# A change to a kernel

A Trainium2 kernel in Tile for eight cores. Each change is traced through the code before it is run; then its result is given, and at the end why.

## The inputs

From the reference program:

~~~python
kernel_name = 'mk_flamingo_gated_d1_seqx_r8_c419df'
~~~

The reference program's inputs, by name, type and shape, before any split over the cores:

~~~text
x: bfloat16 [8, 256, 128]
ctx_1024: bfloat16 [8, 512, 128]
g_xattn: bfloat16 [1]
g_ffn: bfloat16 [1]
L0_xattn_ln_gamma: bfloat16 [128]
L0_xattn_ln_beta: bfloat16 [128]
L0_xattn_w_q: bfloat16 [128, 1024]
L0_xattn_w_kv: bfloat16 [128, 2048]
L0_xattn_w_out: bfloat16 [1024, 128]
L0_xattn_b_out: bfloat16 [128]
L0_xattn_gate: bfloat16 [1]
L0_ffn_gate_w: bfloat16 [128, 8]
L0_ffn_w1: bfloat16 [8, 128, 512]
L0_ffn_w2: bfloat16 [8, 512, 128]
~~~

## The kernel

This version passes the check below.

~~~python
import math
from concourse import bass, mybir
from concourse.libnrt import PhysicalAddress, get_dma_mask_from_physical, logical_to_physical_core_id
_AX = ("core_a", "core_b", "hbm")
F32 = mybir.dt.float32
BF = mybir.dt.bfloat16
I32 = mybir.dt.int32
ACT = mybir.ActivationFunctionType
ALU = mybir.AluOpType
ENG = mybir.EngineType
X = mybir.AxisListType.X
def input_shard_spec():
    return {"x": (_AX, None, None), "ctx_1024": (_AX, None, None)}
def kernel(tc, ins, outs):
    nc = tc.nc
    out = outs[0]
    V, S, G, T = nc.vector, nc.scalar, nc.gpsimd, nc.tensor
    NP = 8
    CAP = 160.0
    EPS = 1e-5
    with (
        tc.manual_schedule(engines={ENG.PE, ENG.Activation, ENG.DVE}),
        tc.sbuf_pool(name="const", bufs=1) as cp,
        tc.sbuf_pool(name="work", bufs=3) as wp,
        tc.psum_pool(name="ps_j", bufs=3) as psj,
    ):
        S.preload_act_table_set("natural_log_exp_and_others")
        x_sb = cp.tile([128, 2, 128], BF, name="x_sb")
        ctx_sb = cp.tile([128, 4, 128], BF, name="ctx_sb")
        wqa = cp.tile([128, 256], BF, name="wqa")
        wqb = cp.tile([128, 768], BF, name="wqb")
        wka = cp.tile([128, 256], BF, name="wka")
        wkb = cp.tile([128, 768], BF, name="wkb")
        wv = cp.tile([128, 1024], BF, name="wv")
        wo = cp.tile([128, 8, 128], BF, name="wo")
        w1 = cp.tile([128, 8, 512], BF, name="w1")
        w2 = cp.tile([128, 8, 4, 128], BF, name="w2")
        gw = cp.tile([128, 8], BF, name="gw")
        gb = cp.tile([128, 2], BF, name="gb")
        brow = cp.tile([1, 128], BF, name="brow")
        bcol = cp.tile([128, 1], BF, name="bcol")
        gta = cp.tile([128, 2], BF, name="gta")
        gtf = cp.tile([128, 1], BF, name="gtf")
        nc.sync.dma_start(out=x_sb[:], in_=ins["x"][0].rearrange("(p q) d -> p q d", q=2))
        nc.scalar.dma_start(out=ctx_sb[:], in_=ins["ctx_1024"][0].rearrange("(p k) d -> p k d", k=4))
        nc.sync.dma_start(out=wka[:], in_=ins["L0_xattn_w_kv"][:, 0:256])
        nc.scalar.dma_start(out=gb[:, 0:1], in_=ins["L0_xattn_ln_gamma"][:].unsqueeze(1))
        nc.sync.dma_start(out=gb[:, 1:2], in_=ins["L0_xattn_ln_beta"][:].unsqueeze(1))
        nc.sync.dma_start(out=wqa[:], in_=ins["L0_xattn_w_q"][:, 0:256])
        nc.sync.dma_start(out=wv[:], in_=ins["L0_xattn_w_kv"][:, 1024:2048])
        nc.sync.dma_start(out=wkb[:], in_=ins["L0_xattn_w_kv"][:, 256:1024])
        nc.sync.dma_start(out=wqb[:], in_=ins["L0_xattn_w_q"][:, 256:1024])
        nc.sync.dma_start(out=wo[:], in_=ins["L0_xattn_w_out"].rearrange("(c p) d -> p c d", p=128))
        nc.sync.dma_start(out=bcol[:], in_=ins["L0_xattn_b_out"][:].unsqueeze(1))
        nc.sync.dma_start(out=w1[:], in_=ins["L0_ffn_w1"].rearrange("e d f -> d e f"))
        nc.sync.dma_start(out=w2[:], in_=ins["L0_ffn_w2"].rearrange("e (p c) d -> p e c d", c=4))
        ident = cp.tile([128, 128], BF, name="ident")
        tri_i = cp.tile([128, 128], BF, name="tri_i")
        tri_s = cp.tile([128, 128], BF, name="tri_s")
        ones = cp.tile([128, 256], BF, name="ones")
        onef = cp.tile([128, 1], F32, name="onef")
        gg = cp.tile([128, 18], BF, name="gg")
        warm = cp.tile([128, 512], BF, name="warm")
        wgt = cp.tile([128, 2, 8], F32, name="wgt")
        eps1 = cp.tile([128, 1], F32, name="eps1")
        eps2 = cp.tile([128, 1], F32, name="eps2")
        every = cp.tile([128, 8, 256], BF, name="every")
        allc = cp.tile([1, 8, 8], BF, name="allc")
        rmask = cp.tile([1, 8, 128], BF, name="rmask")
        vaug = cp.tile([128, 4, 16, 66], BF, name="vaug")
        V.memset(ones[:], 1.0)
        V.memset(warm[:], 0.0)
        V.memset(eps1[:], EPS)
        V.memset(eps2[:], EPS * EPS)
        V.memset(onef[:], 1.0)
        V.memset(vaug[:, :, :, 64:65], 1.0)
        V.memset(gg[:, 8:9], 1.0 / 128)
        V.memset(gg[:, 17:18], 0.0)
        G.dma_start(out=gta[:, 0:1], in_=ins["g_xattn"][:].partition_broadcast(128))
        G.dma_start(out=gta[:, 1:2], in_=ins["L0_xattn_gate"][:].partition_broadcast(128))
        G.affine_select(out=ident[:], in_=ones[:, 0:128], compare_op=ALU.is_equal, fill=0.0, base=0, pattern=[[-1, 128]], channel_multiplier=1)
        G.dma_start(out=brow[:], in_=ins["L0_xattn_b_out"][:].unsqueeze(0))
        G.dma_start(out=gw[:], in_=ins["L0_ffn_gate_w"][:, :])
        G.dma_start(out=gtf[:], in_=ins["g_ffn"][:].partition_broadcast(128))
        pid = nc.partition_id()
        tabd = nc.inline_tensor(_rank_table(), name="rank_table")
        G.dma_start(out=rmask[:], in_=tabd[bass.ds(pid, 1), :].rearrange("a (r e) -> a r e", e=128))
        def warmup(n, cols=512):
            d = psj.tile([128, 512], F32, name="wu", tag="pj")
            for i in range(n):
                T.matmul(d[:, 0:cols], ones[:, 0:128], warm[:, 0:cols], start=True, stop=True)
        warmup(5)
        ctxT = cp.tile([128, 512], BF, name="ctxT")
        tp = psj.tile([128, 4, 128], BF, name="tp", tag="pj")
        for k in range(4):
            T.transpose(tp[:, k, :], ctx_sb[:, k, :], ident[:])
        st = cp.tile([128, 2, 6], F32, name="st")
        mv = cp.tile([128, 2, 2], F32, name="mv")
        r1 = cp.tile([128, 2], F32, name="r1")
        xh = cp.tile([128, 2, 128], BF, name="xh")
        xc = cp.tile([128, 2, 128], BF, name="xc")
        for q in range(2):
            V.bn_stats(st[:, q, :], x_sb[:, q, :])
        for q in range(2):
            V.bn_aggr(mv[:, q, :], st[:, q, :])
        S.activation(r1[:], mv[:, :, 1], ACT.Ln, bias=eps2[:], scale=1.0 + EPS)
        S.activation(r1[:], r1[:], ACT.Exp, scale=-0.5)
        S.copy(ctxT[:], tp[:].rearrange("p a b -> p (a b)"))
        gbf = cp.tile([128, 2], F32, name="gbf")
        for q in range(2):
            V.tensor_scalar(xh[:, q, :], x_sb[:, q, :], mv[:, q, 0:1], r1[:, q:q + 1], op0=ALU.subtract, op1=ALU.mult)
        V.tensor_copy(gbf[:], gb[:])
        for q in range(2):
            G.tensor_scalar(xc[:, q, :], x_sb[:, q, :], mv[:, q, 0:1], None, op0=ALU.subtract)
        tga = cp.tile([128, 2], F32, name="tga")
        tgf = cp.tile([128, 1], F32, name="tgf")
        gx = cp.tile([128, 1], F32, name="gx")
        def tanh(dst, src):
            S.activation(dst[:], src[:], ACT.Exp, scale=2.0)
            S.activation(dst[:], dst[:], ACT.Ln, bias=onef[:])
            S.activation(dst[:], dst[:], ACT.Exp, scale=-1.0)
            G.tensor_scalar(dst[:], dst[:], -2.0, 1.0, op0=ALU.mult, op1=ALU.add)
        tanh(tga, gta)
        G.tensor_tensor(gx[:], tga[:, 0:1], tga[:, 1:2], op=ALU.mult)
        G.affine_select(out=tri_i[:], in_=ones[:, 0:128], compare_op=ALU.is_ge, fill=0.0, base=0, pattern=[[1, 128]], channel_multiplier=-1)
        G.affine_select(out=tri_s[:], in_=ones[:, 0:128], compare_op=ALU.is_gt, fill=0.0, base=0, pattern=[[1, 128]], channel_multiplier=-1)
        G.iota(wgt[:], pattern=[[0, 2], [-1, 8]], base=8, channel_multiplier=0, allow_small_or_imprecise_dtypes=True)
        G.memset(allc[:], 0.0)
        wsa = cp.tile([128, 8, 64], F32, name="wsa")
        wsb = cp.tile([128, 8, 32], F32, name="wsb")
        woc = cp.tile([128, 8, 128], BF, name="woc")
        G.tensor_tensor(wsa[:], wo[:, :, 0:64], wo[:, :, 64:128], op=ALU.add)
        a, b, n = wsa, wsb, 32
        while n >= 1:
            G.tensor_tensor(b[:, :, 0:n], a[:, :, 0:n], a[:, :, n:2 * n], op=ALU.add)
            a, b, n = b, a, n // 2
        G.tensor_scalar(a[:, :, 0:1], a[:, :, 0:1], 1.0 / 128, None, op0=ALU.mult)
        G.tensor_tensor(woc[:], wo[:], a[:, :, 0:1].to_broadcast([128, 8, 128]), op=ALU.subtract)
        G.memset(every[:], 0.0)
        xT = cp.tile([128, 256], BF, name="xT")
        qT = cp.tile([128, NP, 256], BF, name="qT")
        kT = cp.tile([128, NP, 512], BF, name="kT")
        recall = cp.tile([128, NP, 2, 2, 1], F32, name="recall")
        aTall = cp.tile([128, NP, 2, 128], BF, name="aTall")
        x2 = cp.tile([128, 2, 128], F32, name="x2")
        xcT = cp.tile([128, 256], BF, name="xcT")
        xr = cp.tile([128, 256], BF, name="xr")
        bh = cp.tile([1, 18], BF, name="bh")
        bc = cp.tile([1, 128], BF, name="bc")
        woT = cp.tile([128, 8, 128], BF, name="woT")
        wgg = cp.tile([128, 8, 18], BF, name="wgg")
        pts, pvs, ats = {}, {}, {}
        def proj_k(p, ev=None):
            a = psj.tile([128, 512], F32, name="kq", tag="pj")
            w = wka[:, p * 128:(p + 1) * 128] if p < 2 else wkb[:, (p - 2) * 128:(p - 1) * 128]
            T.matmul(a[:], w, ctxT[:], start=True, stop=True)
            (ev or V.tensor_copy)(kT[:, p, :], a[:])
        def proj_q(p, n=2, ev=None):
            b = psj.tile([128, n, 256], F32, name="qq", tag="pj")
            for i in range(n):
                r = p + i
                w = wqa[:, r * 128:(r + 1) * 128] if r < 2 else wqb[:, (r - 2) * 128:(r - 1) * 128]
                T.matmul(b[:, i], w, xT[:], start=True, stop=True)
            (ev or V.tensor_copy)(qT[:, p:p + n, :], b[:])
        def proj_v(j, kk):
            a = psj.tile([128, 2, 4, 64], F32, name="vv", tag="pj")
            for i in range(2):
                k = kk * 2 + i
                T.matmul(a[:, i], ctxT[:, k * 128:(k + 1) * 128], wv[:, j * 256:j * 256 + 256], start=True, stop=True)
            V.tensor_scalar(vaug[:, kk * 2:kk * 2 + 2, j * 4:j * 4 + 4, 0:64], a[:], gx[:], None, op0=ALU.mult)
        with (
            tc.psum_pool(name="ps_s", bufs=2) as pss,
            tc.psum_pool(name="ps_o", bufs=1) as pso,
        ):
            opT = pso.tile([128, 256], F32, name="opT", tag="op")
            def smm(p, kh):
                sc = pss.tile([128, 2, 2, 256], F32, name="sc", tag="sc")
                for i in range(2):
                    kc = kh * 2 + i
                    for h in range(2):
                        T.matmul(sc[:, h, i, :], kT[h * 64:h * 64 + 64, p, kc * 128:(kc + 1) * 128], qT[h * 64:h * 64 + 64, p, :], start=True, stop=True)
                pts[p, kh] = sc
            def sexp(p, kh):
                pt = wp.tile([128, 2, 2, 256], BF, name="pt", tag="pt", bufs=5)
                S.activation(pt[:], pts[p, kh][:], ACT.Exp, scale=0.125)
                pts[p, kh] = pt
            def pvmm(p, kh):
                if kh == 0:
                    pvs[p] = psj.tile([128, 2, 2, 65], F32, name="pv", tag="pj")
                pv, pt = pvs[p], pts[p, kh]
                for i in range(2):
                    kc = kh * 2 + i
                    for h in range(2):
                        for q in range(2):
                            first = kh == 0 and i == 0 and h == 0 and q == 0
                            T.matmul(pv[:, q, h, :], pt[:, h, i, q * 128:(q + 1) * 128], vaug[:, kc, 2 * p + h, 0:65], start=first, stop=(kc == 3), skip_group_check=True)
            def norm(p):
                pv = pvs[p]
                V.reciprocal(recall[:, p], pv[:, :, :, 64:65])
                at = wp.tile([128, 2, 2, 64], BF, name="at", tag="at")
                V.tensor_tensor(at[:], pv[:, :, :, 0:64], recall[:, p].to_broadcast([128, 2, 2, 64]), op=ALU.mult)
                ats[p] = at
            def outp(p, copy=True):
                at = ats[p]
                ta = psj.tile([128, 2, 128], BF, name="ta", tag="pj")
                for q in range(2):
                    T.transpose(ta[:, q, :], at[:, q, :, :].rearrange("p h d -> p (h d)"), ident[:])
                if copy:
                    V.tensor_copy(aTall[:, p], ta[:])
                ats[p] = ta
            def outT(p):
                if p == 0:
                    T.matmul(opT[:], bc[:], ones[0:1, :], start=True, stop=False, skip_group_check=True)
                    for q in range(2):
                        T.matmul(opT[:, q * 128:(q + 1) * 128], xc[:, q, :], ident[:], start=False, stop=False, skip_group_check=True)
                T.matmul(opT[:], woc[:, p, :], aTall[:, p].rearrange("p a b -> p (a b)"), start=False, stop=(p == NP - 1), skip_group_check=True)
            def logits(lg, p):
                for q in range(2):
                    if p < 0:
                        T.matmul(lg[:, q, :], ones[0:1, 0:128], bh[:], start=(q == 0), stop=False, skip_group_check=True)
                        T.matmul(lg[:, q, :], xr[:, q * 128:(q + 1) * 128], gg[:], start=False, stop=False, skip_group_check=True)
                    else:
                        T.matmul(lg[:, q, :], aTall[:, p, q, :], wgg[:, p, :], start=False, stop=(p == NP - 1), skip_group_check=True)
            warmup(1)
            tx = psj.tile([128, 2, 128], BF, name="tx", tag="pj")
            for q in range(2):
                T.transpose(tx[:, q, :], xh[:, q, :], ident[:])
            V.tensor_scalar(xT[:], tx[:].rearrange("p a b -> p (a b)"), gbf[:, 0:1], gbf[:, 1:2], op0=ALU.mult, op1=ALU.add)
            proj_k(0, S.copy)
            txr = pss.tile([128, 2, 128], BF, name="txr", tag="sc")
            for q in range(2):
                T.transpose(txr[:, q, :], x_sb[:, q, :], ident[:])
            S.copy(xr[:], txr[:].rearrange("p a b -> p (a b)"))
            proj_q(0, 1)
            proj_k(1, None)
            smm(0, 0)
            sexp(0, 0)
            proj_v(0, 0)
            proj_q(1, 1)
            smm(0, 1)
            sexp(0, 1)
            proj_v(0, 1)
            proj_k(2)
            bf = cp.tile([1, 128], F32, name="bf")
            bg = cp.tile([1, 9], F32, name="bg")
            def small():
                bs = cp.tile([1, 1], F32, name="bs")
                V.tensor_scalar(bf[:], brow[:], gx[0:1, :], 0.0, op0=ALU.mult, op1=ALU.add, accum_out=bs[:])
                G.tensor_scalar(bs[:], bs[:], 1.0 / 128, None, op0=ALU.mult)
                G.tensor_scalar(bc[:], bf[:], bs[:], None, op0=ALU.subtract)
            def small2():
                gf = cp.tile([128, 8], F32, name="gf")
                gm = psj.tile([128, 8], F32, name="gm", tag="pj")
                T.matmul(gm[:], ones[:, 0:128], gw[:], start=True, stop=True)
                V.scalar_tensor_tensor(gf[:], gm[:], -1.0 / 128, gw[:], op0=ALU.mult, op1=ALU.add)
                G.tensor_copy(gg[:, 0:8], gf[:])
                G.tensor_tensor(gg[:, 9:17], gf[:], gg[:, 0:8], op=ALU.subtract)
            def small3():
                gm = psj.tile([1, 9], F32, name="gm", tag="pj")
                T.matmul(gm[:], bcol[:], gg[:, 0:9], start=True, stop=False)
                T.matmul(gm[:], bcol[:], gg[:, 9:18], start=False, stop=True)
                V.tensor_scalar(bg[:], gm[:], gx[0:1, :], None, op0=ALU.mult)
                G.tensor_copy(bh[:, 0:9], bg[:])
                G.tensor_tensor(bh[:, 9:18], bg[:], bh[:, 0:9], op=ALU.subtract)
            def wot(i):
                tw = psj.tile([128, 4, 128], BF, name="tw", tag="pj")
                for c in range(4):
                    T.transpose(tw[:, c, :], wo[:, i * 4 + c, :], ident[:])
                S.copy(woT[:, i * 4:i * 4 + 4, :], tw[:])
            def wog():
                wp_ = psj.tile([128, 8, 18], F32, name="wp_", tag="pj")
                for c in range(8):
                    T.matmul(wp_[:, c, :], woT[:, c, :], gg[:], start=(c == 0), stop=True, skip_group_check=True)
                wf = cp.tile([128, 8, 9], F32, name="wf")
                V.tensor_reduce(wf[:], wp_[:].rearrange("p c (h e) -> p c e h", h=2), axis=X, op=ALU.add)
                G.tensor_copy(wgg[:, :, 0:9], wf[:])
                G.tensor_tensor(wgg[:, :, 9:18], wf[:], wgg[:, :, 0:9], op=ALU.subtract)
            before = {p: [lambda p=p: proj_k(p + 2)] for p in range(1, 6)}
            after = {
                0: [small, lambda: proj_v(1, 0), lambda: proj_q(3, 1, S.copy)],
                1: [lambda: proj_v(1, 1), lambda: proj_q(4, 2, S.copy)],
                2: [small2, lambda: proj_v(2, 0)],
                3: [lambda: proj_v(2, 1), lambda: proj_q(6, 2, S.copy)],
                4: [lambda: proj_v(3, 0), lambda: outT(0), lambda: outT(1), lambda: wot(0)],
                5: [lambda: proj_v(3, 1), lambda: outT(2), lambda: outT(3), lambda: wot(1), small3],
                6: [lambda: outT(4), lambda: outT(5), wog, lambda: tanh(tgf, gtf)],
            }
            for p in range(NP - 1):
                smm(p + 1, 0)
                sexp(p + 1, 0)
                smm(p + 1, 1)
                if p == 0:
                    proj_q(2, 1, S.copy)
                sexp(p + 1, 1)
                if p > 0:
                    outp(p - 1)
                for f in before.get(p, []):
                    f()
                pvmm(p, 0)
                pvmm(p, 1)
                norm(p)
                for f in after.get(p, []):
                    f()
            p = NP - 1
            pvmm(p, 0)
            outp(p - 1)
            pvmm(p, 1)
            lg = psj.tile([128, 2, 18], F32, name="lg", tag="pj")
            wz = psj.tile([128, 512], F32, name="wz", tag="pj")
            def fill(n, cols):
                for i in range(n):
                    T.matmul(wz[:, 0:cols], ones[:, 0:128], warm[:, 0:cols], start=True, stop=True)
            g1 = cp.tile([128, NP * 4], F32, name="g1")
            g2 = cp.tile([128, NP * 4], F32, name="g2")
            good = cp.tile([128, 1], F32, name="good")
            ngood = cp.tile([1, 1], I32, name="ngood")
            rcf = recall[:].rearrange("p a b c d -> p (a b c d)")
            pv = pvs[p]
            V.reciprocal(recall[:, p], pv[:, :, :, 64:65])
            tas, tz = [], []
            for q in range(2):
                at = wp.tile([128, 2, 64], BF, name="at", tag="at")
                V.tensor_tensor(at[:], pv[:, q, :, 0:64], recall[:, p, q].to_broadcast([128, 2, 64]), op=ALU.mult)
                tas.append(at)
                if q == 0:
                    V.tensor_scalar(g1[:], rcf, 1e-30, None, op0=ALU.is_ge)
            V.scalar_tensor_tensor(g2[:], rcf, 1e30, g1[:], op0=ALU.is_le, op1=ALU.mult, accum_out=good[:])
            fill(1, 256)
            outT(p - 1)
            fill(1, 256)
            logits(lg, -1)
            for q in range(2):
                ta = pss.tile([128, 128], BF, name="ta", tag="sc")
                T.transpose(ta[:], tas[q][:].rearrange("p h d -> p (h d)"), ident[:])
                tz.append(ta)
                logits(lg, q)
            gp = psj.tile([1, 1], F32, name="gp", tag="pj")
            T.matmul(gp[:], good[:], onef[:], start=True, stop=True)
            for q in range(2):
                V.tensor_copy(aTall[:, p, q], tz[q][:])
            S.copy(ngood[:], gp[:])
            fill(1, 256)
            logits(lg, 2)
            logits(lg, 3)
            outT(p)
            S.copy(xcT[:], opT[:])
            for i in range(4, NP):
                logits(lg, i)
            fill(1, 128)
            flag = nc.values_load(ngood[:], min_val=0, max_val=128 * NP * 4, skip_runtime_bounds_check_because="the value is only compared, never used as an address")
            with tc.If(flag < 128 * NP * 4):
                _exact_attention(tc, nc, cp, pss, psj, NP, qT, kT, vaug, ident, aTall)
                logits(lg, -1)
                for p in range(NP):
                    outT(p)
                    logits(lg, p)
                S.copy(xcT[:], opT[:])
        with (
            tc.psum_pool(name="ps_h", bufs=3) as psh,
            tc.psum_pool(name="ps_y", bufs=2) as psy,
        ):
            st2 = cp.tile([128, 2, 6], F32, name="st2")
            mv2 = cp.tile([128, 2, 2], F32, name="mv2")
            r2 = cp.tile([128, 2], F32, name="r2")
            lv = cp.tile([128, 2], F32, name="lv")
            lgs = cp.tile([128, 2, 9], F32, name="lgs")
            mx = cp.tile([128, 2, 1], F32, name="mx")
            ls = cp.tile([128, 2, 8], F32, name="ls")
            eq = cp.tile([128, 2, 8], F32, name="eq")
            m2 = cp.tile([128, 2, 1], F32, name="m2")
            oh = cp.tile([128, 2, 8], BF, name="oh")
            ohf = cp.tile([128, 2, 8], F32, name="ohf")
            ohw = cp.tile([128, 2, 8], F32, name="ohw")
            cnt = cp.tile([1, 8], BF, name="cnt")
            pe = cp.tile([128, 2, 8], F32, name="pe")
            pr = cp.tile([128, 2], F32, name="pr")
            rt = cp.tile([128, 2], F32, name="rt")
            rs = cp.tile([128, 2], F32, name="rs")
            lw = cp.tile([128, 2], F32, name="lw")
            ps_ = cp.tile([128, 2, 8], F32, name="ps_")
            pos = cp.tile([128, 2, 1], F32, name="pos")
            wt = cp.tile([128, 2], F32, name="wt")
            yacc = cp.tile([128, 2, 128], F32, name="yacc")
            y = cp.tile([128, 2, 128], BF, name="y")
            NS = 16
            hbs, yps, yts = {}, {}, {}
            def ffn1(s, dve=False):
                q, e = divmod(s, 8)
                h = psh.tile([128, 4, 128], F32, name="h", tag="h")
                for c in range(4):
                    T.matmul(h[:, c, :], w1[:, e, c::4], xcT[:, q * 128:(q + 1) * 128], start=True, stop=True)
                hb = wp.tile([128, 4, 128], BF, name="hb", tag="hb", bufs=6)
                if dve:
                    V.tensor_scalar_max(hb[:], h[:], 0.0)
                else:
                    S.activation(hb[:], h[:], ACT.Relu)
                hbs[s] = hb
            def ffn2(s):
                e = s % 8
                if s < 8 and s % 4 == 0:
                    yt = psy.tile([128, 4, 128], F32, name="yp", tag="yp")
                    for i in range(4):
                        yps[s + i] = yt[:, i, :]
                    yts[s // 4] = yt
                elif s in (8, 9, 12, 14):
                    yps[s] = psj.tile([128, 128], F32, name="yj", tag="pj")[:]
                elif s >= 8:
                    yps[s] = psy.tile([128, 128], F32, name="yp", tag="yp")[:]
                for c in range(4):
                    T.matmul(yps[s], hbs[s][:, c, :], w2[:, e, c, :], start=(c == 0 and (s >= 8 or s % 4 == 0)), stop=(c == 3), skip_group_check=True)
            def comb4(t):
                z = wp.tile([128, 4, 128], F32, name="z", tag="z", bufs=2)
                V.tensor_tensor(z[:], yts[t][:], ohf[:, 0, t * 4:t * 4 + 4].unsqueeze(2).to_broadcast([128, 4, 128]), op=ALU.mult)
                G.tensor_tensor(z[:, 0:2], z[:, 0:2], z[:, 2:4], op=ALU.add)
                if t == 0:
                    G.tensor_tensor(yacc[:, 0, :], z[:, 0], z[:, 1], op=ALU.add)
                else:
                    G.tensor_tensor(z[:, 0], z[:, 0], z[:, 1], op=ALU.add)
                    G.tensor_tensor(yacc[:, 0, :], z[:, 0], yacc[:, 0, :], op=ALU.add)
            def comb(s):
                e = s - 8
                dst = y[:, 1, :] if s == NS - 1 else yacc[:, 1, :]
                src = x2[:, 1, :] if s == 8 else yacc[:, 1, :]
                V.scalar_tensor_tensor(dst, yps[s], ohw[:, 1, e:e + 1], src, op0=ALU.mult, op1=ALU.add)
            ffn1(0)
            tx2 = psj.tile([128, 2, 128], BF, name="tx2", tag="pj")
            for q in range(2):
                T.transpose(tx2[:, q, :], xcT[:, q * 128:(q + 1) * 128], ident[:])
            V.tensor_reduce(lgs[:], lg[:].rearrange("p q (h e) -> p q e h", h=2), axis=X, op=ALU.add)
            V.reduce_max(mx[:], lgs[:, :, 0:8], axis=X)
            V.tensor_tensor(ls[:], lgs[:, :, 0:8], mx[:].to_broadcast([128, 2, 8]), op=ALU.subtract)
            V.scalar_tensor_tensor(eq[:], ls[:], 0.0, wgt[:], op0=ALU.is_ge, op1=ALU.mult)
            V.bn_stats(st2[:, 0, :], tx2[:, 0, :])
            V.reduce_max(m2[:], eq[:], axis=X)
            V.bn_stats(st2[:, 1, :], tx2[:, 1, :])
            V.tensor_tensor(oh[:], wgt[:], m2[:].to_broadcast([128, 2, 8]), op=ALU.is_equal)
            V.bn_aggr(mv2[:, 0, :], st2[:, 0, :])
            V.tensor_tensor(ohf[:], wgt[:], m2[:].to_broadcast([128, 2, 8]), op=ALU.is_equal)
            V.bn_aggr(mv2[:, 1, :], st2[:, 1, :])
            ffn1(1)
            ffn1(2)
            ffn2(0)
            cn = psj.tile([128, 8], F32, name="cn", tag="pj")
            for q in range(2):
                T.matmul(cn[:], ones[:, 0:128], oh[:, q, :], start=(q == 0), stop=(q == 1))
            V.tensor_copy(cnt[:], cn[0:1, :])
            for q in range(2):
                V.tensor_scalar(x2[:, q, :], tx2[:, q, :], lgs[:, q, 8:9], None, op0=ALU.add)
            with tc.collective(replica_groups=[list(range(8))], shared_outs=[allc[:]], sems=1) as cc:
                inc = cc.remote_dma_broadcast_einops(allc[:], cnt[:], remote_sem=cc.sems[0], repeat="R p c -> S p R c")
                cc.wait_inc(cc.sems[0], inc, acquire=[allc[:]])
            ffn1(3)
            ffn2(1)
            ffn1(4)
            ffn2(2)
            S.activation(lv[:], mv2[:, :, 1], ACT.Ln, bias=eps1[:])
            S.activation(r2[:], lv[:], ACT.Exp, scale=-0.5)
            G.tensor_scalar(rt[:], r2[:], tgf[:], None, op0=ALU.mult)
            ffn1(5, True)
            cu = psj.tile([128, 2, 8], F32, name="cu", tag="pj")
            for q in range(2):
                T.matmul(cu[:, q, :], tri_i[:], oh[:, q, :], start=(q == 0), stop=False, skip_group_check=True)
                T.matmul(cu[:, q, :], tri_i[:] if q == 1 else tri_s[:], oh[:, 1 - q, :], start=False, stop=False, skip_group_check=True)
            for q in range(2):
                S.activation(pe[:, q, :], ls[:, q, :], ACT.Exp, scale=r2[:, q:q + 1], accum_out=pr[:, q:q + 1])
            ffn2(3)
            comb4(0)
            V.reciprocal(rs[:], pr[:])
            V.tensor_tensor(lw[:], rs[:], rt[:], op=ALU.mult)
            for s in range(6, NS):
                ffn1(s)
                ffn2(s - 2)
                if s == 6:
                    for r in range(8):
                        T.matmul(cu[:], rmask[:, r, :], allc[:, r, :].unsqueeze(1).to_broadcast([1, 2, 8]), start=False, stop=(r == 7), skip_group_check=True)
                    V.tensor_mul(ps_[:], cu[:], ohf[:])
                    V.reduce_sum(pos[:], ps_[:], axis=X)
                    V.scalar_tensor_tensor(wt[:], pos[:, :, 0], CAP, lw[:], op0=ALU.is_le, op1=ALU.mult)
                    V.tensor_tensor(ohw[:], ohf[:], wt[:].unsqueeze(2).to_broadcast([128, 2, 8]), op=ALU.mult)
                if s == 9:
                    comb4(1)
                if s >= 10:
                    comb(s - 2)
                if s == 13:
                    V.scalar_tensor_tensor(y[:, 0, :], yacc[:, 0, :], wt[:, 0:1], x2[:, 0, :], op0=ALU.mult, op1=ALU.add)
            for s in range(NS - 2, NS):
                ffn2(s)
                comb(s)
        with tc.collective(replica_groups=[list(range(8))], shared_outs=[every[:]], sems=1) as cc:
            for arm in tc.SwitchCoreId([mybir.EngineType.Pool], n=128):
                r = arm.logical % 8
                dst = logical_to_physical_core_id(arm.logical - r)
                pa = PhysicalAddress.from_phys(dst)
                mask = get_dma_mask_from_physical(int(arm) % 128, dst)
                for q in range(2):
                    cc.remote_dma(every[:, r, q * 128:(q + 1) * 128], y[:, q, :], remote_sem=cc.sems[0], pid=pa.pnc, routing_id=pa.rid, dma_engine_mask=mask)
                if r == 0:
                    total = 0
                    for rr in range(8):
                        src = logical_to_physical_core_id(arm.logical + rr)
                        total += 2 * bin(get_dma_mask_from_physical(src, dst)).count("1")
                    cc.wait_inc(cc.sems[0], total, acquire=[every[:]])
        nc.sync.dma_start(out=out[:, :, :].rearrange("r (p q) d -> p r (q d)", q=2), in_=every[:])
def _exact_attention(tc, nc, cp, pss, psj, NP, qT, kT, vaug, ident, aTall):
    V, S, T = nc.vector, nc.scalar, nc.tensor
    kp = cp.tile([128, 512], BF, name="f_kp")
    qp = cp.tile([128, 256], BF, name="f_qp")
    vp = cp.tile([128, 4, 2, 66], BF, name="f_vp")
    at = cp.tile([128, 2, 2, 64], BF, name="f_at")
    mx = cp.tile([128, 1], F32, name="f_mx")
    rl = cp.tile([128, 1], F32, name="f_rl")
    pf = cp.tile([128, 4, 128], BF, name="f_pf")
    pT = cp.tile([128, 4, 128], BF, name="f_pT")
    with tc.For_i(0, NP) as i:
        V.tensor_copy(kp[:], kT[:, bass.ds(i, 1), :].rearrange("p a b -> p (a b)"))
        V.tensor_copy(qp[:], qT[:, bass.ds(i, 1), :].rearrange("p a b -> p (a b)"))
        V.tensor_copy(vp[:, :, :, 0:65], vaug[:, :, bass.ds(i * 2, 2), 0:65])
        for q in range(2):
            for h in range(2):
                hs = slice(h * 64, h * 64 + 64)
                sc = pss.tile([128, 512], F32, name="f_sc", tag="sc")
                T.matmul(sc[:], qp[hs, q * 128:(q + 1) * 128], kp[hs, :], start=True, stop=True)
                V.reduce_max(mx[:], sc[:], axis=X)
                V.tensor_scalar_mul(mx[:], mx[:], -0.125)
                S.activation(pf[:].rearrange("p a b -> p (a b)"), sc[:], ACT.Exp, bias=mx[:], scale=0.125)
                tp = pss.tile([128, 4, 128], BF, name="f_tp", tag="sc")
                for k in range(4):
                    T.transpose(tp[:, k, :], pf[:, k, :], ident[:])
                V.tensor_copy(pT[:], tp[:])
                pv = pss.tile([128, 65], F32, name="f_pv", tag="sc")
                for k in range(4):
                    T.matmul(pv[:], pT[:, k, :], vp[:, k, h, 0:65], start=(k == 0), stop=(k == 3))
                V.reciprocal(rl[:], pv[:, 64:65])
                V.tensor_scalar(at[:, q, h, :], pv[:, 0:64], rl[:], None, op0=ALU.mult)
        ta = pss.tile([128, 2, 128], BF, name="f_ta", tag="sc")
        for q in range(2):
            T.transpose(ta[:, q, :], at[:, q, :, :].rearrange("p h d -> p (h d)"), ident[:])
        V.tensor_copy(aTall[:, bass.ds(i, 1), :, :].rearrange("p a b c -> p (a b) c"), ta[:])
def _rank_table():
    import ml_dtypes
    import numpy as np
    t = np.zeros((8, 1024), ml_dtypes.bfloat16)
    for r in range(8):
        t[r, : r * 128] = 1.0
    return t
~~~

## The check

Each version is built for the chip and then run in the instruction-level simulator with its race detector on. The run must end, and the outputs must be finite and agree with the reference within bounds. A version can fail by a data race, a semaphore race, a deadlock, NaN or inf, wrong values, a read of memory that it has not written, or a refusal by the build. The simulator fills memory that was never written with NaN and refuses most reads of bytes that still belong to an earlier tile. Tile gives a tile its slot at its first write; tiles of one tag take their slots in the order in which the code first writes them, while other ready work may be reordered; a deadlock over slots is found when the kernel is built.

## Change 1, to the kernel above

~~~diff
--- before.py
+++ after.py
@@ -55,8 +55,7 @@
         nc.sync.dma_start(out=w1[:], in_=ins["L0_ffn_w1"].rearrange("e d f -> d e f"))
         nc.sync.dma_start(out=w2[:], in_=ins["L0_ffn_w2"].rearrange("e (p c) d -> p e c d", c=4))
         ident = cp.tile([128, 128], BF, name="ident")
-        tri_i = cp.tile([128, 128], BF, name="tri_i")
-        tri_s = cp.tile([128, 128], BF, name="tri_s")
+        tri = cp.tile([128, 128], BF, name="tri")
         ones = cp.tile([128, 256], BF, name="ones")
         onef = cp.tile([128, 1], F32, name="onef")
         gg = cp.tile([128, 18], BF, name="gg")
@@ -122,8 +121,9 @@
             G.tensor_scalar(dst[:], dst[:], -2.0, 1.0, op0=ALU.mult, op1=ALU.add)
         tanh(tga, gta)
         G.tensor_tensor(gx[:], tga[:, 0:1], tga[:, 1:2], op=ALU.mult)
-        G.affine_select(out=tri_i[:], in_=ones[:, 0:128], compare_op=ALU.is_ge, fill=0.0, base=0, pattern=[[1, 128]], channel_multiplier=-1)
-        G.affine_select(out=tri_s[:], in_=ones[:, 0:128], compare_op=ALU.is_gt, fill=0.0, base=0, pattern=[[1, 128]], channel_multiplier=-1)
+        for q in range(2):
+            ks = slice(q * 64, q * 64 + 64)
+            G.affine_select(out=tri[ks].rearrange("p (a b) -> p a b", a=2), in_=ones[ks, 0:128].rearrange("p (a b) -> p a b", a=2), compare_op=ALU.is_ge, fill=0.0, base=-q, pattern=[[1, 2], [2, 64]], channel_multiplier=-2)
         G.iota(wgt[:], pattern=[[0, 2], [-1, 8]], base=8, channel_multiplier=0, allow_small_or_imprecise_dtypes=True)
         G.memset(allc[:], 0.0)
         wsa = cp.tile([128, 8, 64], F32, name="wsa")
@@ -212,7 +212,7 @@
                 if p == 0:
                     T.matmul(opT[:], bc[:], ones[0:1, :], start=True, stop=False, skip_group_check=True)
                     for q in range(2):
-                        T.matmul(opT[:, q * 128:(q + 1) * 128], xc[:, q, :], ident[:], start=False, stop=False, skip_group_check=True)
+                        T.matmul(opT[:].rearrange("p (h q j) -> p q h j", h=2, q=2)[:, q], xc[:, q, :], ident[:].rearrange("p (h j) -> p h j", h=2), start=False, stop=False, skip_group_check=True)
                 T.matmul(opT[:], woc[:, p, :], aTall[:, p].rearrange("p a b -> p (a b)"), start=False, stop=(p == NP - 1), skip_group_check=True)
             def logits(lg, p):
                 for q in range(2):
@@ -225,12 +225,12 @@
             tx = psj.tile([128, 2, 128], BF, name="tx", tag="pj")
             for q in range(2):
                 T.transpose(tx[:, q, :], xh[:, q, :], ident[:])
-            V.tensor_scalar(xT[:], tx[:].rearrange("p a b -> p (a b)"), gbf[:, 0:1], gbf[:, 1:2], op0=ALU.mult, op1=ALU.add)
+            V.tensor_scalar(xT[:].rearrange("p (h q j) -> p q h j", h=2, q=2), tx[:].rearrange("p q (h j) -> p q h j", h=2), gbf[:, 0:1], gbf[:, 1:2], op0=ALU.mult, op1=ALU.add)
             proj_k(0, S.copy)
             txr = pss.tile([128, 2, 128], BF, name="txr", tag="sc")
             for q in range(2):
                 T.transpose(txr[:, q, :], x_sb[:, q, :], ident[:])
-            S.copy(xr[:], txr[:].rearrange("p a b -> p (a b)"))
+            S.copy(xr[:].rearrange("p (h q j) -> p q h j", h=2, q=2), txr[:].rearrange("p q (h j) -> p q h j", h=2))
             proj_q(0, 1)
             proj_k(1, None)
             smm(0, 0)
@@ -459,8 +459,8 @@
             ffn1(5, True)
             cu = psj.tile([128, 2, 8], F32, name="cu", tag="pj")
             for q in range(2):
-                T.matmul(cu[:, q, :], tri_i[:], oh[:, q, :], start=(q == 0), stop=False, skip_group_check=True)
-                T.matmul(cu[:, q, :], tri_i[:] if q == 1 else tri_s[:], oh[:, 1 - q, :], start=False, stop=False, skip_group_check=True)
+                T.matmul(cu[:, q, :], tri[:], oh[:, q, :], start=(q == 0), stop=False, skip_group_check=True)
+            T.matmul(cu[:, 1, :], ones[:, 0:128], oh[:, 0, :], start=False, stop=False, skip_group_check=True)
             for q in range(2):
                 S.activation(pe[:, q, :], ls[:, q, :], ACT.Exp, scale=r2[:, q:q + 1], accum_out=pr[:, q:q + 1])
             ffn2(3)
@@ -486,21 +486,23 @@
             for s in range(NS - 2, NS):
                 ffn2(s)
                 comb(s)
-        with tc.collective(replica_groups=[list(range(8))], shared_outs=[every[:]], sems=1) as cc:
-            for arm in tc.SwitchCoreId([mybir.EngineType.Pool], n=128):
-                r = arm.logical % 8
-                dst = logical_to_physical_core_id(arm.logical - r)
-                pa = PhysicalAddress.from_phys(dst)
-                mask = get_dma_mask_from_physical(int(arm) % 128, dst)
-                for q in range(2):
-                    cc.remote_dma(every[:, r, q * 128:(q + 1) * 128], y[:, q, :], remote_sem=cc.sems[0], pid=pa.pnc, routing_id=pa.rid, dma_engine_mask=mask)
-                if r == 0:
-                    total = 0
-                    for rr in range(8):
-                        src = logical_to_physical_core_id(arm.logical + rr)
-                        total += 2 * bin(get_dma_mask_from_physical(src, dst)).count("1")
-                    cc.wait_inc(cc.sems[0], total, acquire=[every[:]])
-        nc.sync.dma_start(out=out[:, :, :].rearrange("r (p q) d -> p r (q d)", q=2), in_=every[:])
+        for hf in range(2):
+            hs = slice(hf * 64, hf * 64 + 64)
+            with tc.collective(replica_groups=[list(range(8))], shared_outs=[every[hs]], sems=1) as cc:
+                for arm in tc.SwitchCoreId([mybir.EngineType.Pool], n=128):
+                    r = arm.logical % 8
+                    dst = logical_to_physical_core_id(arm.logical - r)
+                    pa = PhysicalAddress.from_phys(dst)
+                    mask = get_dma_mask_from_physical(int(arm) % 128, dst)
+                    for q in range(2):
+                        cc.remote_dma(every[hs, r, q * 128:(q + 1) * 128], y[q * 64:q * 64 + 64, hf, :], remote_sem=cc.sems[0], pid=pa.pnc, routing_id=pa.rid, dma_engine_mask=mask)
+                    if r == 0:
+                        total = 0
+                        for rr in range(8):
+                            src = logical_to_physical_core_id(arm.logical + rr)
+                            total += 2 * bin(get_dma_mask_from_physical(src, dst)).count("1")
+                        cc.wait_inc(cc.sems[0], total, acquire=[every[hs]])
+            nc.sync.dma_start(out=out[:, hf * 128:(hf + 1) * 128, :].rearrange("r (p q) d -> p r (q d)", q=2), in_=every[hs])
 def _exact_attention(tc, nc, cp, pss, psj, NP, qT, kT, vaug, ident, aTall):
     V, S, T = nc.vector, nc.scalar, nc.tensor
     kp = cp.tile([128, 512], BF, name="f_kp")
~~~

### Trace

1. Hunks in order.
 - Tiles: `tri_i` and `tri_s` go, one `tri` [128,128] BF comes; `cp` shrinks.
 - Pool: two `affine_select` calls write `tri[0:64]` and `tri[64:128]`.
 - `outT(0)`: the residual matmuls write a strided view of `opT`, with a viewed `ident`.
 - `xT` and `xr`: evacuations with permuted columns.
 - `cu`: two `tri` matmuls plus one with `ones`.
 - Tail: one gather becomes two, each over 64 partitions of `every`, each with its own collective, `cc.sems[0]`, wait and output DMA.

2. Column meaning. `x_sb` holds token 2p+q at (p,q). `xT[:].rearrange("p (h q j) -> p q h j", h=2, q=2)` takes `tx` split as p = h*64+j, so column h*128+q*64+j holds token 2(h*64+j)+q = 128h+2j+q. First: q=0, h=0, j=0 gives column 0, token 0. Middle: q=1, h=0, j=5 gives column 69, token 11. Last: column 255, token 255. Source and destination views are both [128,2,2,64], and every column is written once. Three free dimensions on DVE match the width of the existing `vaug` write. `xr` gets the same mapping through `S.copy`; PSUM is only read there, SBUF is written, so the PSUM narrow-write rule does not apply.

3. Does the residual land on the same columns? `opT[...][:, q]` is [128,2,64] at columns h*128+q*64+j, and the moving operand `ident` is viewed as (h j), so its column p = h*64+j selects `xc[p, q, :]`. Token 128h+2j+q goes to the matching column. `opT` is 256 fp32, 1 KiB, inside one bank. The earlier `bc` matmul with `start=True` set every column's bit, so both strided writes add, as the Trainium skill's PSUM page states for a write without the first flag. The attention terms come from `aTall`, whose columns follow `qT`, hence `xT`. They agree.

4. Do the other consumers mix orders? `logits` uses `xr[:, q*128:(q+1)*128]` and `aTall[:, p, q, :]`: both are now block q = half h. `tx2` transposes `xcT` by the same 128-column blocks. `lgs`, `oh`, `ohf`, `ls`, `x2`, `wt`, `yps` and `y` are all indexed by that block. The old meaning of index 1 (odd tokens) appears only in `cu` and the tail, both changed. `_exact_attention` works in column blocks of `qp` and writes `aTall` by block, so the fallback agrees too.

5. The triangle. For q, partition offset c and column (a,b), the value is -q - 2c + a + 2b. With c counted from the slice start, row q*64+c is token 2c+q and column a*64+b is token 2b+a, so the test is token(row) <= token(column). q=0, c=0: all 128 columns one. q=1, c=0: value a+2b-1, so only column 0 (token 0) is zero. q=1, c=63: value a+2b-127, so only column 127 remains. This is right for a slice-relative channel index. An absolute index would give q=1 values 128 lower, at most -2, and rows 64..127 all zero. The printed lines do not define the index, and the Trainium skill does not say for this instruction. The choice `base=-q` is consistent only with the relative reading. It remains an open risk of wrong capacity positions, visible only if a token crosses `CAP`.

6. Operand legality there: output and input both start at partition 64 on 64 partitions, in SBUF, on Pool. Output view [64,2,64] matches pattern counts 2 and 64. `ones` is memset by DVE beforehand. Both halves of `tri` are written long before `cu`, and Tile tracks the accesses.

7. `cu` accumulation. q=0 writes `cu[:,0,:]` with start, clearing the bank's bits; q=1 writes `cu[:,1,:]` onto clear bits and overwrites. Then `ones` times `oh[:,0,:]` adds the whole count of the first half to the second. At s == 6, eight `rmask` matmuls add earlier ranks' counts to both, the last with stop. Position of a token in half 1 = count of half 0 + inclusive count within half 1. This equals the old inclusive count by token. No column is read before being written, since both were overwritten first.

8. Tail mapping. For hf, q: `every[hs, r, q*128:...]` receives `y[q*64:q*64+64, hf, :]`, both [64,128]. Destination partition hf*64+j, field q, holds token 128hf+2j+q. The output slice `out[:, hf*128:(hf+1)*128, :]` with (p q), p=64, reads partition hf*64+j, field q, as row 128hf+2j+q. First: hf=0, j=0, q=0, row 0. Last: hf=1, j=63, q=1, row 255. The (q d) merge has strides 128 and 1 and merges. Partition changes between source and destination are made through dim 0 only, as the DMA page requires.

9. Wait counts. Each collective has two remote DMAs per rank, and `total` adds 2 × popcount per sender inside the hf loop, reset by `total = 0`. If the engine count of a transfer followed its 64 partitions rather than the mask, would this differ? 64 divides by 16, 8, 4, 2 and 1, so a power-of-two mask still gives each engine a share. The mask helper is not printed, yet the count is formed exactly as before per DMA.

10. Cross-collective ordering. Non-root cores do not wait in the first gather, so a fast core enters the second while the root still waits on the first. Can second-gather increments satisfy the first wait? Each `with tc.collective(... sems=1)` asks for a semaphore; whether the number is reused is not printed. The collectives' ready signals, which peers wait for, stand between a core's entry and remote writes into it; a reuse on the root would have to follow the root's wait. Could ready signals of the two gathers be confused with one another? The first broadcast synchronised all cores, this pair does not, so that is the new exposure; the builder's bookkeeping is unseen.

11. Deadlock? The root's first wait needs only sends that the cores, the root included, issue before entering the second gather. No core's first send depends on the second. Pool has no other pending work that `y` needs: `comb4(1)` is issued at s == 9, before both. No cycle follows.

12. Memory races at the tail. The first output DMA reads `every[0:64]` while second-gather writes land in `every[64:128]`: disjoint partitions. `acquire=[every[hs]]` precedes each read on the root. On other ranks `every` holds the `G.memset` zeros, so no unwritten bytes are read. `y[:, 0, :]` is finished at s == 13 and `y[:, 1, :]` at s == 15, both before their sends by tracked dependency.

13. Weighing. The permutation, triangle, accumulation and gather close by index. Two residual risks remain: a semaphore race between back-to-back gathers, and the channel index at partition 64. The riskiest new access is the second gather's remote write to `every[64:128]`, closed by its own `cc.wait_inc(cc.sems[0], total, acquire=[every[hs]])`. The forecast is a pass, with the semaphore race as the main alternative.

Verdict before the run: it passes the check (chance of passing: 75 in 100).

### Result

The version failed with a semaphore race.

~~~text
concourse.bass_interp.WorkerRaceCondition: Worker process crashed during simulation: 2 (exit code 1), 8 (exit code 1)
Worker 2 raised bass_rust.SemaphoreRace: Pool (I-1170) waits for semaphore $255 monotonic_255 >= 32, which can be met by core 0 (I-1156) (incremented it to 18), core 7 (I-1156) (incremented it to 20), core 5 (I-1156) (incremented it to 22), core 1 (I-1156) (incremented it to 24), core 2 (I-1156) (incremented it to 26), core 4 (I-1156) (incremented it to 28), core 3 (I-1156) (incremented it to 30), core 6 (I-1156) (incremented it to 32) and also by core 7 (I-1156) (incremented it to 20), core 5 (I-1156) (incremented it to 22), core 1 (I-1156) (incremented it to 24), core 2 (I-1156) (incremented [cut]
(The other workers' errors are in this exception's `raised`, and on stderr.)
~~~

## Trying a fix

Step 10 asked whether both gathers' ready signals could be confused. Worker 2's Pool wait I-1170 (>= 32) counts eight I-1156 increments, 18 to 32; the alternative omits core 0's and is cut, likely ending in a second-gather signal. One ready round, with a data semaphore per half, removes it.

~~~diff
--- before.py
+++ after.py
@@ -487,14 +487,14 @@
                 ffn2(s)
                 comb(s)
-        for hf in range(2):
-            hs = slice(hf * 64, hf * 64 + 64)
-            with tc.collective(replica_groups=[list(range(8))], shared_outs=[every[hs]], sems=1) as cc:
-                for arm in tc.SwitchCoreId([mybir.EngineType.Pool], n=128):
-                    r = arm.logical % 8
-                    dst = logical_to_physical_core_id(arm.logical - r)
-                    pa = PhysicalAddress.from_phys(dst)
-                    mask = get_dma_mask_from_physical(int(arm) % 128, dst)
+        with tc.collective(replica_groups=[list(range(8))], shared_outs=[every[:]], sems=2) as cc:
+            for arm in tc.SwitchCoreId([mybir.EngineType.Pool], n=128):
+                r = arm.logical % 8
+                dst = logical_to_physical_core_id(arm.logical - r)
+                pa = PhysicalAddress.from_phys(dst)
+                mask = get_dma_mask_from_physical(int(arm) % 128, dst)
+                for hf in range(2):
+                    hs = slice(hf * 64, hf * 64 + 64)
                     for q in range(2):
-                        cc.remote_dma(every[hs, r, q * 128:(q + 1) * 128], y[q * 64:q * 64 + 64, hf, :], remote_sem=cc.sems[0], pid=pa.pnc, routing_id=pa.rid, dma_engine_mask=mask)
+                        cc.remote_dma(every[hs, r, q * 128:(q + 1) * 128], y[q * 64:q * 64 + 64, hf, :], remote_sem=cc.sems[hf], pid=pa.pnc, routing_id=pa.rid, dma_engine_mask=mask)
                     if r == 0:
                         total = 0
@@ -502,5 +502,7 @@
                             src = logical_to_physical_core_id(arm.logical + rr)
                             total += 2 * bin(get_dma_mask_from_physical(src, dst)).count("1")
-                        cc.wait_inc(cc.sems[0], total, acquire=[every[hs]])
+                        cc.wait_inc(cc.sems[hf], total, acquire=[every[hs]])
+        for hf in range(2):
+            hs = slice(hf * 64, hf * 64 + 64)
             nc.sync.dma_start(out=out[:, hf * 128:(hf + 1) * 128, :].rearrange("r (p q) d -> p r (q d)", q=2), in_=every[hs])
 def _exact_attention(tc, nc, cp, pss, psj, NP, qT, kT, vaug, ident, aTall):
~~~

The tail is again one collective, as in the passing kernel, so no second ready round can meet the first round's wait. Each half's data has its own semaphore and `total`, and each output DMA reads only the acquired half. New risks are `sems=2` and an `acquire` smaller than the shared output. The hidden risk is the channel index of `affine_select` at partition 64. A pass is the likelier outcome. Chance of passing: 82 in 100.

The patched version passed the check.

The pass confirms that with one readiness round for the gather the reported race is gone; the patched version was not run on a chip. The patch removes the second readiness round and keeps the permuted tokens, the two data counts and the two output DMAs. It gives up the separate first gather: all four sends now stand in one arm, so those of half 0 may wait for `y[:, 1, :]`. The channel index was not tested alone. The message is cut before the end of the alternative. Without core 0's increment the seven others of the first gather reach only 30 in all, so the eighth must come from a later round, and the pass without such a round bears this out.

## Why change 1 failed

An increment from another core that a `>=` wait does not count is safe only if it is ordered after that wait or after the increments that the wait counted; the message reports one ordered after neither. A core that has passed its own readiness wait knows what has reached itself, not what has reached its peers.

The gather of `hf` = 0 sends data only to `dst`, and its `cc.wait_inc` stands only under `r == 0`, so once a non-root core has passed its own readiness wait, nothing in it holds back that core's next announcement until its peers have passed theirs. In the passing kernel the all-to-all `allc` exchange stands between its two rounds, and no round follows the gather.

On a chip likely only the checker objects: a core that passes its own 32 shows that every core has already announced readiness, and `every` was cleared before the `allc` exchange (not run).

The trace in hindsight. Step 10 reached the place and left it open. It rightly noted "The first broadcast synchronised all cores, this pair does not", but stopped at "the builder's bookkeeping is unseen". Its "Non-root cores do not wait in the first gather" is false: the wait that failed counts one signal from each of the eight cores, whereas data goes only to `dst`, so it is a readiness wait, and non-root cores have one too. Counting collectives would have shown the case: two before, three after, with no all-to-all exchange between the last two.

Step 10 also has a fast core enter the second gather "while the root still waits on the first". Step 11's finding of no deadlock stands. Step 13 uses `cc.wait_inc(cc.sems[0], total, acquire=[every[hs]])` to close only the remote write to `every[64:128]`, and rightly keeps the semaphore race as its main alternative. That call stands only under `r == 0`, so the first gather's call orders no non-root core's next announcement.

Step 5's doubt about the channel index applies to the patched version as well, unchanged, and that version passed; it was no fault in this check.

To carry over. When one collective is split into two back to back, check that every core's next announcement, not only the receiver's, is ordered after each peer's readiness wait of the first round, or after all the increments which that wait counts. A gather to one root does not give every core such an order, and a `cc.wait_inc` that stands only in the root's arm does not supply it on the other cores.
